# A change to a kernel

A Trainium2 kernel in raw Bass. Each change is traced through the code before it is run; then its result is given, and at the end why.

## The inputs

The reference program's inputs, by name, type and shape:

~~~text
L0_attn_x: float32 [4, 1024, 128]
L0_attn_wq: float32 [128, 128]
L0_attn_wk: float32 [128, 128]
L0_attn_wv: float32 [128, 128]
L0_attn_wo_w: float32 [128, 128]
L0_attn_wo_b: float32 [128]
L0_ffn_gate_w: float32 [128, 8]
L0_ffn_gate_b: float32 [8]
L0_ffn_w1: float32 [8, 128, 512]
L0_ffn_b1: float32 [8, 512]
L0_ffn_w2: float32 [8, 512, 128]
L0_ffn_b2: float32 [8, 128]
L1_attn_Wq: float32 [128, 128]
L1_attn_Wk: float32 [128, 128]
L1_attn_Wv: float32 [128, 128]
L1_attn_Wo: float32 [128, 128]
L1_ffn_w_gate: float32 [352, 128]
L1_ffn_w_up: float32 [352, 128]
L1_ffn_w_down: float32 [128, 352]
~~~

## The kernel

This version passes the check below. Parts that the changes do not touch are left out, as marked.

~~~python
import math
from contextlib import ExitStack
import concourse.bass as bass
from concourse import mybir
P = 128
HALF = 512
TH = HALF // P
DK = 8
G = 4
NG = 4
T = 8
NH = 2
E, FC = 8, 4
BLK = 16
FP4_STEPS = 12
STEPS = [[(0, g, qh, kt) for g in range(NG) for qh in range(NH) for kt in range(T)],
         [(1, g, qh, kt) for g in range(NG) for qh in range(NH) for kt in range(TH * (qh + 1))]]
QUADS = [[(layer, g, qt, kh) for g in range(NG) for qt in range(T)
          for kh in range(NH if layer == 0 else 1 + qt // TH)] for layer in range(2)]
QPG = [len(q) // NG for q in QUADS]
UNITS = [(e, th, fc) for e in range(E) for th in range(NH) for fc in range(FC)]
EARLY = QPG[0] + 3
class Plan:
    def __init__(self, a, b, ahead, quad_slots, lead=0, gap=0, unit_slots=0, ahead_at=0, free_at=0,
                 ffn_at=0, every=1):
        self.a, self.b, self.ahead, self.ffn_at, self.every = a, b, ahead, ffn_at, every
        self.place = [0, 0]
        self.slots = []
        steps = [None] * lead + (STEPS[0] if a else []) + (STEPS[1] if b else []) + [None] * gap
        for i, s in enumerate(steps):
            self.slot(i)["step"] = s
        quads = ((QUADS[0][EARLY:] if a else []) + (QUADS[1] if b else [])
                 + (QUADS[0][:EARLY] if ahead else []))
        assert len(quads) == len(quad_slots)
        if a:
            for u in range(len(UNITS)):
                i = u * unit_slots // len(UNITS)
                self.slot(i)["m1"].append(("unit", u))
                self.slot(i + 1)["y"] = u
        for q, i in zip(quads, quad_slots):
            self.slot(i)["quad"] = q
            layer, g, qt, kh = q
            if qt == T - 1 and kh == NH - 1:
                self.slot(i)["combine"] = (layer, g)
                self.put(i + 1, ("mtr", layer, g))
        n = None
        for i, s in enumerate(steps):
            if s is None:
                continue
            layer, g, qh, kt = s
            self.slot(i + 1)["pv"] = s
            if kt == (T if layer == 0 else TH * (qh + 1)) - 1:
                self.slot(i + 1)["out"] = (layer, g, qh)
                at = self.put(i + 2, ("fin", layer, g, qh))
                if g == NG - 1 and qh == NH - 1:
                    at = max(self.put(at + 1, ("of", layer, i_)) for i_ in range(NH))
                    for i_ in range(NH):
                        self.put(at + 1, ("fp", layer, i_))
        if b:
            self.prepare(1, 0, 0)
        if ahead:
            self.prepare(0, ahead_at, free_at)
        self.number()
    def slot(self, i):
        while len(self.slots) <= i:
            self.slots.append(dict(step=None, pv=None, out=None, quad=None, combine=None, y=None,
                                   m1=[], m2=[], dve=[], sp=[], small=[[] for _ in range(4)]))
        return self.slots[i]
    def put(self, i, event):
        while True:
            s = self.slot(i)
            if event[0] in ("fin", "mtr") or len(s["m1"]) + len(s["m2"]) < 2:
                s["m2"].append(event)
                return i
            i += 1
    def chain(self, layer, i, steps, every=1):
        place = max(self.place[layer], 4 * i)
        at = []
        for e in steps:
            self.slot(place // 4)["small"][place % 4].append(e)
            at.append(place // 4)
            place += every
        self.place[layer] = place
        return at
    def prepare(self, layer, at, free):
        i = self.chain(layer, at, [("stats", layer, t) for t in range(0, T, 2)] + [("means", layer, t) for t in range(0, T, TH)]
                       + [("var", layer)])[-1]
        self.slot(i)["dve"].append(("stat", layer))
        i = self.chain(layer, i + 1, [("norm", layer, t) for t in range(0, T, 2)])[-1]
        for h in range(NH):
            i = self.put(i + 1, ("xT", layer, h))
        first = i
        for q in range(2):
            for h in range(NH):
                for part in (("a", "b") if layer == 0 else ("",)):
                    i = self.put(i + self.every if part != "b" else i, ("pj", layer, q, h, part))
                self.slot(i + 1)["dve"].append(("parts", layer, q, h))
            self.slot(i + 2)["sp"].append(("store", layer, q))
            self.slot(max(i + 3, free))["sp"].append(("load", layer, q))
        if layer == 0:
            i = self.put(i + 1, ("lg",))
            at = self.chain(layer, i + 1, [("best", t) for t in range(0, T, 2)] + [("which", t) for t in range(0, T, 2)]
                            + [("diff",)])[-1]
            self.slot(at)["dve"].append(("gates",))
            at = self.chain(layer, at + 1, [("soft", 0), ("soft", 1), ("soft", 2), ("hits",), ("weigh",), ("cw",)])[-1]
            i2 = max(at, free + 4)
            for h in range(NH):
                i2 = self.put(i2 + 1, ("cT", h))
        i = max(i, free)
        for h in range(NH):
            i = self.put(i + 1, ("v", layer, h))
        if layer == 1:
            for h in range(NH):
                j = self.chain(layer, max(first, self.ffn_at), [("xq", h, k) for k in range(FP4_STEPS)])[-1]
                i = self.put(max(i, j) + 1, ("xqT", h))
            for t in range(T):
                i = self.put(i + 1, ("gu", t, 0))
                i = self.put(i + 1, ("gu", t, 1))
                at = self.chain(layer, i + 1, [("hq", t, k) for k in range(FP4_STEPS)], self.every)
                j = self.put(at[-1] + 1, ("turn", t))
                j = self.put(j + 1, ("down", t))
                i = max(i, at[3])
    def number(self):
        self.misc, self.steps, self.quads, self.outs, self.fins, self.mtrs = {}, {}, {}, {}, {}, {}
        self.combines, self.parts, self.masks, self.at = {}, {}, {}, {}
        for i, s in enumerate(self.slots):
            for e in s["m1"] + s["m2"] + s["dve"] + s["sp"]:
                self.at[e] = i
            for e in s["m1"] + s["m2"]:
                self.misc[e] = len(self.misc)
                if e[0] == "fin":
                    self.fins[e[1:]] = len(self.fins)
                if e[0] == "mtr":
                    self.mtrs[e[1:]] = len(self.mtrs)
            for d, key in ((self.steps, "step"), (self.quads, "quad"), (self.outs, "out"), (self.combines, "combine")):
                if s[key] is not None:
                    d[s[key]] = len(d)
            if s["step"] is not None and s["step"][0] == 1 and s["step"][3] // TH == s["step"][2]:
                self.masks[s["step"]] = len(self.masks)
            for e in s["dve"]:
                if e[0] == "parts":
                    self.parts[e[1:]] = len(self.parts)
MAIN = list(range(len(QUADS[0]) - EARLY + len(QUADS[1])))
PRE = Plan(False, False, True, quad_slots=list(range(22, 22 + EARLY)))
FIRST = Plan(True, False, True, quad_slots=MAIN[:len(QUADS[0]) - EARLY] + list(range(70, 70 + EARLY)), gap=34,
             unit_slots=78, ahead_at=30, free_at=65)
MID = Plan(True, True, True, quad_slots=MAIN + list(range(93, 93 + EARLY)), unit_slots=108, ahead_at=50, free_at=68,
           every=2)
NEAR = Plan(True, True, False, quad_slots=MAIN, unit_slots=108, every=2)
LAST = Plan(False, True, False, quad_slots=list(range(15, 15 + 48)), lead=30, ffn_at=9)
def two_layer_block(nc, x, wqa0, wqb0, wka0, wkb0, wv0, wo0, gate_w, gate_b, w1, b1, w2, b2wo,
                    wq1, wk1, wv1, wo1, wg, wu, wd, rope_c, rope_s, ident_d, diag_d, expert_d, out,
                    scratch):
    f32, bf16, u32 = mybir.dt.float32, mybir.dt.bfloat16, mybir.dt.uint32
    f32, bf16, u32 = mybir.dt.float32, mybir.dt.bfloat16, mybir.dt.uint32
    ALU, ACT, X = mybir.AluOpType, mybir.ActivationFunctionType, mybir.AxisListType.X
    B, S, D = x.shape
    H = NG * G
    F = w1.shape[2]
    F1 = wg.shape[0]
    FH = F1 // 2
    FC1 = -(-F1 // P)
    FL = F1 - (FC1 - 1) * P
    SCALE = 1.0 / math.sqrt(DK)
    EPS = 1e-5
    VW = 16
    OW = 32
    MROW = 6 * DK
    ROWS = MROW + 2
    NEG = -1e30
    ctx = ExitStack()
    with ctx:
        def sb(name, shape, dt=f32):
            return ctx.enter_context(nc.sbuf_tensor(name, shape, dt))
        def ps(name, width):
            return ctx.enter_context(nc.psum_tensor(name, [P, width], f32))
        batch_sems = []
        def sem(name, body=True):
            s = ctx.enter_context(nc.semaphore(name))
            if body:
                batch_sems.append(s)
            return s
        names = ["wqa0", "wqb0", "wka0", "wkb0", "wv0", "wo0", "wq1", "wk1", "wv1", "wo1"]
        W = {n: sb("s_" + n, [P, D]) for n in names}
        gw = sb("gw", [P, E])
        gb = sb("gb", [P, E])
        b1s = sb("b1s", [P, E * FC])
        b2s = sb("b2s", [E + 1, D])
        rc = sb("rc", [P, S])
        rs = sb("rs", [P, S])
        ident = sb("ident", [P, P])
        diag = sb("diag", [P, HALF])
        expert = sb("expert", [P, E])
        wgT = sb("wgT", [P, F1])
        wuT = sb("wuT", [P, F1])
# ... lines 196 to 210 left out
        rb = sb("rb", [P, 2, HALF])
        parts = sb("parts", [P, 2, 3, S], bf16)
        QX = [sb(f"QX{i}", [P, H // 2, S], bf16) for i in range(2)]
        KX = [sb(f"KX{i}", [P, H // 2, S], bf16) for i in range(2)]
        VX = [sb(f"VX{i}", [P, T, H * VW]) for i in range(2)]
        PR = sb("PR", [P, 2, G * HALF])
# ... lines 217 to 227 left out
        topi = sb("topi", [P, T, 8], u32)
        topf = sb("topf", [P, T, 2])
        dv = sb("dv", [P, T])
        ev = sb("ev", [P, T])
        ev1 = sb("ev1", [P, T])
        p1 = sb("p1", [P, T])
        p2 = sb("p2", [P, T])
        hit1 = sb("hit1", [P, T, E])
        hit2 = sb("hit2", [P, T, E])
        cw = sb("cw", [P, T, E])
        cw_n = sb("cw_n", [P, T, E + 1])
        cT = sb("cT", [E + 1, S])
        th = sb("th", [P, FH])
        hs = sb("hs", [P, F1])
        yq = sb("yq", [P, HALF])
        bq = sb("bq", [P, HALF])
        hq = sb("hq", [P, F1])
        NB = (2 * FC1 * D + F1) // BLK
        am = sb("am", [P, NB])
        sc = sb("sc", [P, NB])
        ri = sb("ri", [P, NB])
        xqT = sb("xqT", [P, S])
        hqT = sb("hqT", [P, FC1, P])
        pE = ps("pE", 2 * HALF)
        pM = ps("pM", 2 * HALF)
        pO = ps("pO", HALF)
        pX = [ps(f"pX{i}", HALF) for i in range(2)]
        pY = ps("pY", HALF)
        s_w = sem("s_w", False)
        s_clr = sem("s_clr", False)
        s_pre = sem("s_pre", False)
        s_wq = sem("s_wq", False)
        s_wt = sem("s_wt", False)
        s_we = sem("s_we", False)
        s_dve0 = sem("s_dve0", False)
        s_x = sem("s_x")
        s_xc = sem("s_xc")
        s_xa = sem("s_xa")
        s_ew = sem("s_ew")
        s_out = sem("s_out")
        s_var = sem("s_var")
        s_rstd = sem("s_rstd")
        s_xn = sem("s_xn")
        s_sum = sem("s_sum")
        s_hi = sem("s_hi")
        s_rem = sem("s_rem")
        s_mid = sem("s_mid")
        s_lo = sem("s_lo")
        s_scr = sem("s_scr")
        s_op = sem("s_op")
        s_dv = sem("s_dv")
        s_ev = sem("s_ev")
        s_cw = sem("s_cw")
        s_sc = sem("s_sc")
        s_ex = sem("s_ex")
        s_dm = sem("s_dm")
        s_pv = sem("s_pv")
        s_mx = sem("s_mx")
        s_mr = sem("s_mr")
        s_ng = sem("s_ng")
        s_row = sem("s_row")
        s_oT = sem("s_oT")
        s_mb = sem("s_mb")
        s_mf = [sem(f"s_mf{i}") for i in range(2)]
        s_hu = sem("s_hu")
        s_yf = sem("s_yf")
        s_th = sem("s_th")
        s_hq = sem("s_hq")
        s_xq = sem("s_xq")
        s_dve = sem("s_dve")
        def operand(t, h, lo, hi, rows):
            r = 64 * (h % 2)
            return t[r:r + rows, h // 2, lo:hi]
        x_v = x.rearrange("b (t p) d -> b p t d", p=P)
        out_v = out.rearrange("b (t p) d -> b p t d", p=P)
        set_rows = [[scratch[layer, q].rearrange("(p o) j r n -> o (j r) p n", o=2) for q in range(2)]
                    for layer in range(2)]
        PARTS = ((0, 0, 1, 1, 0, 2), (0, 1, 0, 1, 2, 0))
        o_up, o_dn, o_end = FC1 * D, 2 * FC1 * D, 2 * FC1 * D + F1
        PRf = PR[:, :, :].rearrange("p a n -> p (a n)")
        raw, raw_y, raw_b = PRf[:, 0:o_end], PRf[:, o_end:2 * o_end], PRf[:, 2 * o_end:3 * o_end]
        loads = [(W[n][:, :], a) for n, a in zip(names, (wqa0, wqb0, wka0, wkb0, wv0, wo0, wq1, wk1, wv1, wo1))]
        loads += [(gw[:, :], gate_w), (gb[:, :], gate_b), (b1s[:, :], b1), (b2s[:, :], b2wo),
                  (rc[:, :], rope_c), (rs[:, :], rope_s), (ident[:, :], ident_d),
                  (diag[:, :], diag_d), (expert[:, :], expert_d)]
        for o, w in ((0, wg), (o_up, wu)):
            for c in range(FC1):
                n = min(P, F1 - P * c)
                loads.append((raw[0:n, o + D * c:o + D * c + D], w[P * c:P * c + n, :]))
        loads.append((raw[:, o_dn:o_end], wd))
        def expert_load(e):
            return ((w1r[:, e % 2, :], w1[e]), (w2r[:, e % 2, :, :], w2[e].rearrange("(c p) d -> p c d", p=P)))
        loads += [*expert_load(0), *expert_load(1)]
        LOADED = 16 * len(loads)
        def copy(dst, src):
            return nc.scalar.activation(dst, src, ACT.Copy)
        def mm(dst, lhsT, rhs, start=True, stop=True, **kw):
            return nc.tensor.matmul(dst, lhsT, rhs, start=start, stop=stop, **kw)
        def turn(dst, src):
            return nc.tensor.transpose(dst, src, ident[0:src.shape[0], 0:src.shape[0]])
        v = nc.vector
        links, dve_sem = [0], [s_dve0]
        def link(ins):
            links[0] += 1
            ins.then_inc(dve_sem[0], 1)
            nc.vector.wait_ge(dve_sem[0], links[0])
        def fp4_step(k, src, y, bb, dd, n):
            nb = n // BLK
            K = 2.0 ** 22 + 1.0
            M = 1.5 * 2.0 ** 22
            blocks = lambda t: t.rearrange("p (n k) -> p n k", k=BLK)
            wide = lambda t: t[:, 0:nb].rearrange("p (n o) -> p n o", o=1).to_broadcast([P, nb, BLK])
            if k == 0:
                return v.tensor_reduce(am[:, 0:nb], blocks(src), axis=X, op=ALU.max, apply_absolute_value=True)
            if k == 1:
                return v.tensor_scalar(sc[:, 0:nb], am[:, 0:nb], 1.0 / 6.0, 1e-12, ALU.mult, ALU.max)
# ... lines 344 to 362 left out
        with nc.Block() as block:
            @block.sync
            def _(sp):
                sp.wait_ge(s_clr, 1)
                for dst, src in loads:
                    sp.dma_start(dst, src).then_inc(s_w, 16)
            @block.gpsimd
            def _(pool):
                nc.gpsimd.memset(raw, 0.0).then_inc(s_clr, 1)
                nc.gpsimd.memset(minus_half[:, :], -0.5).then_inc(s_pre, 1)
                nc.gpsimd.memset(cw_n[:, :, :], 1.0).then_inc(s_pre, 1)
                for i in range(2):
                    nc.gpsimd.memset(VX[i][:, :, :], 0.0).then_inc(s_pre, 1)
                    nc.gpsimd.memset(KX[i][:, :, :], 1.0).then_inc(s_pre, 1)
                nc.gpsimd.memset(mparts[1][:, :, :], NEG).then_inc(s_pre, 1)
                pool.wait_ge(s_pre, 7)
                for i in range(2):
                    ones = VX[i][:, :, :].rearrange("p t (h w) -> p (t h) w", w=VW)[:, :, DK:DK + 1]
                    nc.gpsimd.memset(ones, 1.0).then_inc(s_pre, 1)
            @block.scalar
            def _(act):
                act.wait_ge(s_wt, 1)
                copy(wgT[:, :], pE[:, 0:F1]).then_inc(s_we, 1)
                act.wait_ge(s_wt, 2)
                copy(wuT[:, :], pM[:, 0:F1]).then_inc(s_we, 1)
                act.wait_ge(s_wt, 3)
                copy(wdT[:, 0:FC1 - 1, :], pO[:, 0:(FC1 - 1) * P]).then_inc(s_we, 1)
                copy(wdT[0:FL, FC1 - 1, :], pO[0:FL, (FC1 - 1) * P:FC1 * P]).then_inc(s_we, 1)
                act.wait_ge(s_w, LOADED)
                act.wait_ge(s_pre, 9)
            @block.tensor
            def _(pe):
# ... lines 395 to 398 left out
                        n = min(P, F1 - P * c)
                        last = turn(dst[:, P * c:P * c + n], raw[0:n, o + D * c:o + D * c + D])
                    last.then_inc(s_wt, 1)
                for c in range(FC1):
                    n = min(P, F1 - P * c)
                    last = turn(pO[0:n, P * c:P * c + P], raw[:, o_dn + P * c:o_dn + P * c + n])
                last.then_inc(s_wt, 1)
                pe.wait_ge(s_we, 4)
                pe.wait_ge(s_pre, 9)
            @block.vector
            def _(dve):
                dve.wait_ge(s_w, LOADED)
                for k in range(FP4_STEPS - 1):
                    link(fp4_step(k, raw, raw_y, raw_b, raw, o_end))
                fp4_step(FP4_STEPS - 1, raw, raw_y, raw_b, raw, o_end).then_inc(s_wq, 1)
                dve.wait_ge(s_we, 4)
                link(v.memset(pO[:, :], 0.0))
                dve.wait_ge(s_pre, 9)
        def body(plan, x_next, out_prev):
            misc, fills = plan.misc, len(plan.misc)
            n_a = len(STEPS[0]) if plan.a else 0
            mx_a = len(QUADS[0]) - EARLY if plan.a else 0
            loaded = {layer: k + 1 for k, layer in enumerate([1] * plan.b + [0] * plan.ahead)}
            group = {}
            for k, key in enumerate(plan.mtrs):
                group[key] = k
            def filled(e):
                return misc[e] + 1
            def read(e):
                return s_mf[misc[e] % 2], misc[e] // 2 + 1
            def events(s):
                return [(misc[e], e) for e in s["m2"]]
            with nc.Block() as block:
                @block.sync
                def _(sp):
                    if plan.ahead:
                        if plan.a:
                            sp.wait_ge(s_xc, 1)
                        sp.dma_start(x_in[:, :, :], x_next).then_inc(s_x, 16)
                    for s in plan.slots:
                        for e in s["sp"]:
                            layer = e[1]
                            if e[0] == "store":
                                q = e[2]
                                for a, s_part in enumerate((s_hi, s_mid, s_lo)):
                                    sp.wait_ge(s_part, plan.parts[layer, q, NH - 1] + 1)
                                    for j in range(6):
                                        if PARTS[q][j] == a:
                                            sp.dma_start(scratch[layer, q, :, j], parts[:, q, a, :]).then_inc(s_scr, 16)
                            else:
                                q = e[2]
                                sp.wait_ge(s_scr, 96 * (2 * loaded[layer] - 1 + q))
                                if layer == 0 and plan.a:
                                    sp.wait_ge(s_sc, 4 * n_a)
                                    sp.wait_ge(s_mx, 4 * mx_a)
                                for o in range(2):
                                    sp.dma_start((QX, KX)[q][layer][64 * o:64 * o + MROW, :, :],
                                                 set_rows[layer][q][o]).then_inc(s_op, 16)
                        for k, e in events(s):
                            if e[0] == "mtr":
                                layer, g = e[1:]
                                sp.wait_ge(*read(e))
                                if layer == 0 and g == 0 and plan.a:
                                    sp.wait_ge(s_sc, 4 * n_a)
                                for j in range(G):
                                    h = G * g + j
                                    for a in range(2):
                                        r = 64 * (h % 2) + MROW + a
                                        sp.dma_start(QX[layer][r:r + 1, h // 2, :].rearrange("o (q n) -> o q n", n=P),
                                                     mT[T * j:T * j + T, a, :]).then_inc(s_row, 16)
                        if s["y"] is not None and (s["y"] + 1) % (NH * FC) == 0:
                            e = s["y"] // (NH * FC)
                            sp.wait_ge(s_hu, s["y"] + 1)
                            if e < E - 1:
                                sp.wait_ge(s_mb, filled(("unit", s["y"] + 1)))
                            for dst, src in expert_load((e + 2) % E):
                                sp.dma_start(dst, src).then_inc(s_ew, 16)
                    if plan.b:
                        sp.wait_ge(*read(max([("fp", 1, NH - 1), ("down", T - 1)], key=misc.get)))
                        sp.dma_start(out_prev, x_b[:, :, :]).then_inc(s_out, 16)
                        sp.wait_ge(s_out, 16)
                    if plan.a:
                        sp.wait_ge(s_ew, 32 * E)
                    sp.wait_ge(s_scr, 192 * len(loaded))
                    sp.wait_ge(s_op, 64 * len(loaded))
                    if group:
                        sp.wait_ge(s_row, 128 * len(group))
                @block.gpsimd
                def _(pool):
                    stats_done = 0
                    waiting = []
                    for i, s in enumerate(plan.slots):
                        for n, layer, q, h in waiting:
                            pool.wait_ge(s_mid, n + 1)
                            if layer == 1:
                                pool.wait_ge(*read(("pj", 1, q, h, "")))
                            nc.gpsimd.tensor_tensor(parts[:, q, 2, HALF * h:HALF * h + HALF], rb[:, n % 2, :],
                                                    parts[:, q, 1, HALF * h:HALF * h + HALF],
                                                    ALU.subtract).then_inc(s_lo, 1)
                        waiting = []
                        for e in s["dve"]:
                            if e[0] == "stat":
                                stats_done += 1
                                pool.wait_ge(s_var, stats_done)
                                nc.gpsimd.tensor_tensor(rstd[:, :], var[:, :], minus_half[:, :],
                                                        ALU.pow).then_inc(s_rstd, 1)
                            if e[0] == "parts":
                                _, layer, q, h = e
                                n = plan.parts[layer, q, h]
                                waiting.append((n, layer, q, h))
                                if layer == 0:
                                    pool.wait_ge(s_hi, n + 1)
                                    nc.gpsimd.tensor_tensor(rb[:, n % 2, :], ra[:, n % 2, :],
                                                            parts[:, q, 0, HALF * h:HALF * h + HALF],
                                                            ALU.subtract).then_inc(s_rem, 1)
                        for k, e in events(s):
                            if e[0] == "pj" and e[4] == "b":
                                n = plan.parts[e[1:4]]
                                pool.wait_ge(*read(e[:4] + ("a",)))
                                pool.wait_ge(*read(e))
                                nc.gpsimd.tensor_tensor(ra[:, n % 2, :], ra[:, n % 2, :], rb[:, n % 2, :],
                                                        ALU.add).then_inc(s_sum, 1)
                        if s["step"] in plan.masks:
                            layer, g, qh, kt = s["step"]
                            n = plan.steps[s["step"]]
                            off = P * (kt - TH * qh)
                            pool.wait_ge(s_ex, 4 * (n + 1))
                            blk = PR[:, n % 2, :].rearrange("p (j n) -> p j n", j=G)[:, :, off:off + P]
                            nc.gpsimd.affine_select(out=blk, in_=blk, compare_op=ALU.is_ge, fill=0.0, base=0,
                                                    pattern=[[0, G], [1, P]], channel_multiplier=-1).then_inc(s_dm, 1)
                @block.scalar
                def _(act):
                    if plan.a:
                        copy(xnT_a[:, :], xnT[:, :]).then_inc(s_xa, 1)
                    def exps(s, js):
                        if s["step"] is None:
                            return
                        layer, g, qh, kt = s["step"]
                        n = plan.steps[s["step"]]
                        off = 0 if layer == 0 else max(0, P * (kt - TH * qh))
                        if n >= 2:
                            act.wait_ge(s_pv, n - 1)
                        for j in js:
                            k = 4 * n + j
                            act.wait_ge(s_sc, k + 1)
                            bank = HALF * (k % 2)
                            nc.scalar.activation(PR[:, n % 2, HALF * j + off:HALF * j + HALF],
                                                 pE[:, bank + off:bank + HALF], ACT.Exp,
                                                 scale=SCALE).then_inc(s_ex, 1)
                    for i, s in enumerate(plan.slots):
                        exps(s, (0, 1))
                        for e in s["m1"]:
                            u = e[1]
                            ex, _, fc = UNITS[u]
                            k = misc[e]
                            act.wait_ge(s_mb, k + 1)
                            if u >= 2:
                                act.wait_ge(s_hu, u - 1)
                            nc.scalar.activation(hid[u % 2][:, :], pX[k % 2][:, :], ACT.Relu,
                                                 bias=b1s[:, FC * ex + fc:FC * ex + fc + 1]).then_inc(s_mf[k % 2], 1)
                        if s["out"] is not None:
                            k = plan.outs[s["out"]]
                            act.wait_ge(s_pv, plan.steps[s["pv"]] + 1)
                            if k >= 2:
                                act.wait_ge(s_mb, filled(("fin",) + list(plan.outs)[k - 2]))
                            copy(oT[k % 2][:, :], pO[:, :]).then_inc(s_oT, 1)
                        for e in s["dve"]:
                            if e[0] == "parts":
                                _, layer, q, h = e
                                n = plan.parts[layer, q, h]
                                half = slice(HALF * h, HALF * h + HALF)
                                if layer == 0:
                                    if plan.b:
                                        act.wait_ge(s_scr, 192)
                                    act.wait_ge(s_sum, n + 1 - (2 * NH if plan.b else 0))
                                    copy(parts[:, q, 0, half], ra[:, n % 2, :]).then_inc(s_hi, 1)
                                else:
                                    act.wait_ge(*read(("pj", 1, q, h, "")))
                                    copy(parts[:, q, 1, half], rb[:, n % 2, :]).then_inc(s_mid, 1)
                        exps(s, (2, 3))
                        for k, e in events(s):
                            if e[0] == "xT":
                                act.wait_ge(s_mb, k + 1)
                                copy(xnT[:, HALF * e[2]:HALF * e[2] + HALF], pX[k % 2][:, :]).then_inc(s_mf[k % 2], 1)
                            if e[0] == "pj" and e[1] == 1:
                                _, layer, q, h, _ = e
                                act.wait_ge(s_mb, k + 1)
                                copy(parts[:, q, 0, HALF * h:HALF * h + HALF], pX[k % 2][:, :]).then_inc(s_hi, 1)
                            if e[0] == "v":
                                act.wait_ge(s_mb, k + 1)
                                _, layer, h = e
                                if layer == 0 and plan.a:
                                    act.wait_ge(s_pv, n_a)
                                dst = VX[layer][:, TH * h:TH * h + TH, :].rearrange("p t (h w) -> p (t h) w", w=VW)
                                copy(dst[:, :, 0:DK], pX[k % 2][:, :].rearrange("p (u w) -> p u w", w=DK)).then_inc(s_mf[k % 2], 1)
                            if e[0] == "cT":
                                act.wait_ge(s_mb, k + 1)
                                copy(cT[:, HALF * e[1]:HALF * e[1] + HALF], pX[k % 2][0:E + 1, :]).then_inc(s_mf[k % 2], 1)
                            if e[0] == "xqT":
                                act.wait_ge(s_mb, k + 1)
                                copy(xqT[:, HALF * e[1]:HALF * e[1] + HALF], pX[k % 2][:, :]).then_inc(s_mf[k % 2], 1)
                            if e[0] == "gu":
                                act.wait_ge(s_mb, k + 1)
                                nc.scalar.activation(th[:, :], pX[k % 2][:, 0:FH], ACT.Tanh, scale=0.5).then_inc(s_th, 1)
                            if e[0] == "turn":
                                act.wait_ge(s_mb, k + 1)
                                copy(hqT[:, 0:FC1 - 1, :], pX[k % 2][:, 0:(FC1 - 1) * P])
                                copy(hqT[0:FL, FC1 - 1, :], pX[k % 2][0:FL, (FC1 - 1) * P:FC1 * P]).then_inc(s_mf[k % 2], 1)
                            if e[0] == "of":
                                act.wait_ge(s_mb, k + 1)
                                copy(ofT[:, HALF * e[2]:HALF * e[2] + HALF], pX[k % 2][:, :]).then_inc(s_mf[k % 2], 1)
                        for e in s["dve"]:
                            if e[0] == "parts" and e[1] == 0:
                                _, layer, q, h = e
                                n = plan.parts[layer, q, h]
                                act.wait_ge(s_rem, n + 1 - (2 * NH if plan.b else 0))
                                copy(parts[:, q, 1, HALF * h:HALF * h + HALF], rb[:, n % 2, :]).then_inc(s_mid, 1)
                            if e[0] == "gates":
                                act.wait_ge(s_dv, 1)
                                nc.scalar.activation(ev[:, :], dv[:, :], ACT.Exp).then_inc(s_ev, 1)
                @block.tensor
                def _(pe):
                    def score(s, j):
                        layer, g, qh, kt = s["step"]
                        n = plan.steps[s["step"]]
                        off = 0 if layer == 0 else max(0, P * (kt - TH * qh))
                        h, k = G * g + j, 4 * n + j
                        if k >= 2:
                            pe.wait_ge(s_ex, k - 1)
                        bank = HALF * (k % 2)
                        mm(pE[:, bank + off:bank + HALF], operand(KX[layer], h, P * kt, P * kt + P, ROWS),
                           operand(QX[layer], h, HALF * qh + off, HALF * qh + HALF, ROWS)).then_inc(s_sc, 1)
                    def quad_pair(s, pair):
# ... lines 632 to 635 left out
                        if pair == 0 and s["quad"] == QUADS[layer][0]:
                            pe.wait_ge(s_op, 64 * loaded[layer])
                        for j in (2 * pair, 2 * pair + 1):
                            k = 4 * i + j
                            if k >= 2:
                                pe.wait_ge(s_mr, k - 1)
                            h = G * g + j
                            w = HALF if layer == 0 else min(HALF, P * (qt + 1) - HALF * kh)
                            bank = HALF * (k % 2)
                            mm(pM[:, bank:bank + w], operand(QX[layer], h, P * qt, P * qt + P, MROW),
                               operand(KX[layer], h, HALF * kh, HALF * kh + w, MROW)).then_inc(s_mx, 1)
                    def project(k, w, h):
                        return mm(pX[k % 2][:, :], w[:, :], xnT[:, HALF * h:HALF * h + HALF])
                    normed = 0
                    for s in plan.slots:
# ... lines 651 to 672 left out
                        if s["pv"] is not None:
                            layer, g, qh, kt = s["pv"]
                            n = plan.steps[s["pv"]]
                            lastk = T - 1 if layer == 0 else TH * (qh + 1) - 1
                            off = 0 if layer == 0 else max(0, P * (kt - TH * qh))
                            pe.wait_ge(s_ex, 4 * (n + 1))
                            if s["pv"] in plan.masks:
# ... lines 680 to 682 left out
                            for j in range(G):
                                h = G * g + j
                                last = mm(pO[OW * j:OW * j + VW, off:HALF], VX[layer][:, kt, VW * h:VW * h + VW],
                                          PR[:, n % 2, HALF * j + off:HALF * j + HALF],
                                          start=kt == 0, stop=kt == lastk, skip_group_check=True)
                            last.then_inc(s_pv, 1)
                        if s["step"] is not None:
# ... lines 690 to 692 left out
                        if s["y"] is not None:
# ... lines 694 to 698 left out
                            for t in range(TH):
                                last = mm(pY[:, P * t:P * t + P], hid[u % 2][:, P * t:P * t + P], w2r[:, ex % 2, fc, :],
                                          start=fc == 0 and t == 0, stop=fc == FC - 1, skip_group_check=True)
                            last.then_inc(s_hu, 1)
                        for k, e in events(s):
                            if k >= 2:
                                pe.wait_ge(s_mf[k % 2], k // 2)
                            if e[0] in ("pj", "v", "lg"):
                                for h in range(NH) if e[0] == "lg" else [e[3 if e[0] == "pj" else 2]]:
                                    pe.wait_ge(*read(("xT", 0 if e[0] == "lg" else e[1], h)))
                            elif e[0] != "xT" and k >= 1:
                                pe.wait_ge(s_mf[(k - 1) % 2], (k + 1) // 2)
                            if e[0] == "xT":
                                for t in range(TH):
                                    normed += 1
                                    pe.wait_ge(s_xn, normed)
                                    last = turn(pX[k % 2][:, P * t:P * t + P], xn[:, TH * e[2] + t, :])
                            if e[0] == "pj":
                                _, layer, q, h, part = e
                                last = project(k, W["w" + "qk"[q] + part + str(layer)], h)
                            if e[0] == "lg":
                                for t in range(T):
# ... lines 721 to 771 left out
                def _(dve):
# ... lines 773 to 779 left out
                    def maxima(s, js):
# ... lines 781 to 783 left out
                        for j in js:
                            k = 4 * plan.quads[s["quad"]] + j
                            w = HALF if layer == 0 else min(HALF, P * (qt + 1) - HALF * kh)
                            dst = mparts[layer][:, T * j + qt, kh:kh + 1]
                            bank = HALF * (k % 2)
# ... lines 789 to 791 left out
                            if layer == 0 or P * (qt + 1) > HALF * (kh + 1):
                                v.tensor_reduce(dst, pM[:, bank:bank + w], axis=X, op=ALU.max).then_inc(s_mr, 1)
                            else:
                                v.tensor_tensor_reduce(out=junk[k % 2][:, 0:w], in0=pM[:, bank:bank + w],
                                                       in1=diag[:, HALF - w:HALF], scale=1.0, scalar=NEG,
                                                       op0=ALU.add, op1=ALU.max, accum_out=dst).then_inc(s_mr, 1)
                    def flat(t, i):
                        return t[:, TH * i:TH * i + TH, :].rearrange("p t d -> p (t d)")
                    def own():
                        if links[0]:
                            dve.wait_ge(s_dve, links[0])
                    def count(ins):
                        links[0] += 1
                        ins.then_inc(s_dve, 1)
                    def small_step(e):
# ... lines 807 to 821 left out
                        if kind == "norm":
                            dve.wait_ge(s_rstd, loaded[e[1]])
                            if e[1] == 0 and t0 == 0 and plan.b:
                                dve.wait_ge(s_mb, filled(("xqT", NH - 1)))
# ... lines 826 to 863 left out
                        if kind == "xq":
# ... lines 865 to 871 left out
                            if k == FP4_STEPS - 1:
                                ins.then_inc(s_xq, 1)
                            else:
                                count(ins)
                        if kind == "hq":
# ... lines 877 to 881 left out
                            if k == FP4_STEPS - 1:
                                ins.then_inc(s_hq, 1)
                            else:
                                count(ins)
                    for s in plan.slots:
# ... lines 887 to 893 left out
                        if s["combine"] is not None:
                            dve.wait_ge(s_mr, 4 * (plan.quads[s["quad"]] + 1))
                            v.tensor_reduce(mneg[:, :], mparts[s["combine"][0]][:, :, :], axis=X, op=ALU.max,
                                            negate=True).then_inc(s_ng, 1)
                            dve.wait_ge(s_ng, plan.combines[s["combine"]] + 1)
                        if s["y"] is not None and s["y"] % FC == FC - 1:
# ... lines 900 to 908 left out
                        for k, e in events(s):
                            if e[0] == "pj":
                                _, layer, q, h, part = e
                                n = plan.parts[layer, q, h]
                                half = slice(HALF * h, HALF * h + HALF)
                                dve.wait_ge(s_mb, k + 1)
                                if n >= 2:
                                    dve.wait_ge(s_lo, n - 1)
                                if part == "a":
                                    v.tensor_tensor(ra[:, n % 2, :], pX[k % 2][:, :], rc[:, half], ALU.mult).then_inc(s_mf[k % 2], 1)
                                elif part == "b":
                                    v.tensor_tensor(rb[:, n % 2, :], pX[k % 2][:, :], rs[:, half], ALU.mult).then_inc(s_mf[k % 2], 1)
                                else:
                                    dve.wait_ge(s_hi, n + 1)
                                    v.tensor_tensor(rb[:, n % 2, :], pX[k % 2][:, :], parts[:, q, 0, half],
                                                    ALU.subtract).then_inc(s_mf[k % 2], 1)
                            if e[0] == "lg":
# ... lines 926 to 965 left out
        def tokens(view, b):
            return view[bass.ds(b, 1)].rearrange("o p t d -> (o p) t d")
        body(PRE, x_v[0], None)
        body(FIRST, x_v[1], None)
        with nc.Fori(0, B - 2) as b:
            body(MID, tokens(x_v[2:B], b), tokens(out_v, b))
        body(NEAR, None, out_v[B - 2])
        body(LAST, None, out_v[B - 1])
def kernel(**inputs):
# ... lines 975 to 978 left out
    D, S, E = 128, 1024, 8
# ... lines 980 to 1008 left out
    for name, v in arrays.items():
        v = arrays[name] = np.ascontiguousarray(v)
        args.append(nc.dram_tensor("in_" + name, v.shape, mybir.dt.from_np(v.dtype), kind="ExternalInput").ap())
    out = nc.dram_tensor("out_0", a["L0_attn_x"].shape, mybir.dt.float32, kind="ExternalOutput").ap()
    scratch = nc.dram_tensor("scratch", (2, 2, 16, 6, 8, S), mybir.dt.bfloat16, kind="Internal").ap()
    two_layer_block(nc, *args, out, scratch)
    r = run_bass_kernel_spmd(nc, [{"in_" + k: v for k, v in arrays.items()}], core_ids=[0])
    return r.results[0]["out_0"]
~~~

## The check

Each version is built for the chip and then run in the instruction-level simulator with its race detector on. The run must end, and the outputs must be finite and agree with the reference within bounds. A version can fail by a data race, a semaphore race, a deadlock, NaN or inf, wrong values, a read of memory that it has not written, or a refusal by the build. The simulator fills memory that was never written with NaN and refuses most reads of bytes that still belong to an earlier tile.

## Change 1, to the kernel above

~~~diff
--- before.py
+++ after.py
@@ -93,7 +93,7 @@
         for q in range(2):
             for h in range(NH):
                 for part in (("a", "b") if layer == 0 else ("",)):
-                    i = self.put(i + self.every if part != "b" else i, ("pj", layer, q, h, part))
+                    i = self.put(i + (self.every if layer == 0 else 1) if part != "b" else i, ("pj", layer, q, h, part))
                 self.slot(i + 1)["dve"].append(("parts", layer, q, h))
             self.slot(i + 2)["sp"].append(("store", layer, q))
             self.slot(max(i + 3, free))["sp"].append(("load", layer, q))
@@ -144,7 +144,7 @@
 PRE = Plan(False, False, True, quad_slots=list(range(22, 22 + EARLY)))
 FIRST = Plan(True, False, True, quad_slots=MAIN[:len(QUADS[0]) - EARLY] + list(range(70, 70 + EARLY)), gap=34,
              unit_slots=78, ahead_at=30, free_at=65)
-MID = Plan(True, True, True, quad_slots=MAIN + list(range(93, 93 + EARLY)), unit_slots=108, ahead_at=50, free_at=68,
+MID = Plan(True, True, True, quad_slots=MAIN + list(range(93, 93 + EARLY)), unit_slots=108, ahead_at=40, free_at=68,
            every=2)
 NEAR = Plan(True, True, False, quad_slots=MAIN, unit_slots=108, every=2)
 LAST = Plan(False, True, False, quad_slots=list(range(15, 15 + 48)), lead=30, ffn_at=9)
@@ -273,7 +273,7 @@
         s_rem = sem("s_rem")
         s_mid = sem("s_mid")
         s_lo = sem("s_lo")
-        s_scr = sem("s_scr")
+        s_scr = [sem(f"s_scr{i}") for i in range(2)]
         s_op = sem("s_op")
         s_dv = sem("s_dv")
         s_ev = sem("s_ev")
@@ -444,10 +444,10 @@
                                     sp.wait_ge(s_part, plan.parts[layer, q, NH - 1] + 1)
                                     for j in range(6):
                                         if PARTS[q][j] == a:
-                                            sp.dma_start(scratch[layer, q, :, j], parts[:, q, a, :]).then_inc(s_scr, 16)
+                                            sp.dma_start(scratch[layer, q, :, j], parts[:, q, a, :]).then_inc(s_scr[q], 16)
                             else:
                                 q = e[2]
-                                sp.wait_ge(s_scr, 96 * (2 * loaded[layer] - 1 + q))
+                                sp.wait_ge(s_scr[q], 96 * loaded[layer])
                                 if layer == 0 and plan.a:
                                     sp.wait_ge(s_sc, 4 * n_a)
                                     sp.wait_ge(s_mx, 4 * mx_a)
@@ -479,7 +479,8 @@
                         sp.wait_ge(s_out, 16)
                     if plan.a:
                         sp.wait_ge(s_ew, 32 * E)
-                    sp.wait_ge(s_scr, 192 * len(loaded))
+                    for q in range(2):
+                        sp.wait_ge(s_scr[q], 96 * len(loaded))
                     sp.wait_ge(s_op, 64 * len(loaded))
                     if group:
                         sp.wait_ge(s_row, 128 * len(group))
@@ -569,7 +570,7 @@
                                 half = slice(HALF * h, HALF * h + HALF)
                                 if layer == 0:
                                     if plan.b:
-                                        act.wait_ge(s_scr, 192)
+                                        act.wait_ge(s_scr[q], 96)
                                     act.wait_ge(s_sum, n + 1 - (2 * NH if plan.b else 0))
                                     copy(parts[:, q, 0, half], ra[:, n % 2, :]).then_inc(s_hi, 1)
                                 else:
~~~

### Trace

1. The hunks in order.
 - `prepare`: layer 1 `pj` spacing becomes 1 where `every` was 2 (MID, NEAR). Layer 0 spacing stays. This shifts slots and `misc` numbers, hence `pX` parity.
 - MID `ahead_at` 50 to 40: layer 0 preparation (`x_in`, `xn`, `xnT`, `parts`, `ra`, `rb`) starts ten slots earlier.
 - `s_scr` becomes two semaphores, indexed by q.
 - Store increments `s_scr[q]`; load waits `96 * loaded[layer]`.
 - The closing waits become 96 per layer on each q.
 - ScalarE's guard on layer 0 `parts` waits `s_scr[q] >= 96`, formerly the total of 192.

2. MID layer 1 slots. The chain has 4 stats, 2 means, 1 var: places 0 to 6, last slot 1. Norms take places 8 to 11, slot 2. `xT` goes to 3 and 4. `pj` now goes to 5, 6, 7, 8. Units sit at `u * 108 // 64` = 0, 1, 3, 5, 6, 8, 10, so slot 5 holds one unit plus one `pj`, which meets the cap of two. Parts land at 6, 7, 8, 9. Store q0 is at 8, load q0 at 9, store q1 at 10, load q1 at 11. LAST already runs layer 1 at spacing 1, but MID is traced for itself below.

3. Does the tighter spacing overwrite `rb[:, n % 2, :]`? For n = 2 (slot 7) VectorE runs `dve.wait_ge(s_lo, n - 1)`, i.e. 1. Pool issues lo for n = 0 at the head of slot 7, after `s_mid >= 1` and `read(pj)`. ScalarE issued that mid copy in slot 6, in its first `dve` loop. Nothing there needs n = 2, so there is no cycle. For n = 3, `s_lo >= 2` comes from Pool at slot 8. No Pool mask wait intervenes, since masks belong to layer 1 steps, slot 64 onward.

4. Is `pX` released too soon? ScalarE writes `parts[:, q, 0]` from `pX` and raises `s_hi`. VectorE waits `s_hi >= n + 1`, subtracts, and only then raises `s_mf`. TensorE refills after `s_mf[k % 2] >= k // 2`. Both readers are covered, and the two engines are never in the bank together. The formula follows the new k.

5. Rest of layer 1: `v` at 9 and 10 (slot 9 has a `fin`, slot 10 a unit, both under the cap). The `xq` chains end at slots 6 and 9, so `xqT` falls at 11 and 12. `gu` starts near 13. Each next `gu` follows `at[3]`, the slot of the fourth `hq` step, so it still comes after that step in VectorE order. The `fp4_step` and `hq` bodies are partly left out; the placement rule between them is unchanged.

6. Layer 0 at 40: stats to var in slots 40 and 41, norms in 42 (places 168 to 171), `xT` from 43, `pj` from about 46, pushed later where slots are full. Can the norms destroy `xn` of layer 1? The first one waits `dve.wait_ge(s_mb, filled(("xqT", NH - 1)))`, an event of slot 12. `xnT` is rewritten by ScalarE after `s_mb` of layer 0's `xT`; the PSUM and TensorE pages of the Trainium skill have matmuls complete in program order, so layer 1's `pj` and `v` reads are over. `xnT_a` was copied by ScalarE at the start of the body.

7. `x_in` is loaded at the start of the body after `s_xc`; the stats' own wait is in left-out lines, but it is a semaphore matter and not one of slot numbers as far as printed. `rstd` for layer 0 is written by Pool after `s_var`, which VectorE raises after its layer 1 norms were issued; the finer wait is in the left-out `small_step`.

8. Does early layer 0 overwrite live attention operands? Loads into `QX[0]`, `KX[0]` are at `max(i + 3, 68)` and wait `s_sc >= 256` and `s_mx >= 4 * 45 = 180`, all old-layer-0 reads. `v` starts after 68 and waits `s_pv >= 64`. `cT` starts at `free + 4` = 72 or later. Layer 0's `out` is at 64, `fin` 65, `of` from 66, `fp` from about 67, so TensorE's bias reads precede the `cT` transposes. These floors did not move.

9. `parts` guard. Could the weaker ScalarE wait let layer 0 q overwrite bytes a layer 1 store still reads? Stores of q read only `parts[:, q, ...]`, six DMAs, 6 * 16 = 96 on `s_scr[q]`. All six must finish for 96, since no other increment is possible yet: the first layer 0 store of q waits `s_hi >= plan.parts[0, q, 1] + 1`, raised after both ScalarE waits for that q. Mid follows hi on ScalarE through `s_rem`; lo on Pool follows `s_mid`. All three planes are guarded.

10. Load waits. Layer 1: 96 on `s_scr[q]`, before any layer 0 store in SP order. Layer 0: 192 = 96 + 96, the full total of that semaphore. The DMA page warns that increments of several DMAs in flight mix; here every wait equals all increments issued so far, so the mix is harmless. With both q stores outstanding before the load at 68, the former total-based 288 could be met by a mixture; the split removes that. PRE and FIRST have `loaded[0] = 1`, wait 96; NEAR and LAST likewise for layer 1. End waits: 192 in MID, 96 elsewhere.

11. Numbering: layer 1 parts at slots 6 to 9 take n = 0 to 3; layer 0 takes 4 to 7. Then `s_sum >= n + 1 - 4` gives 1 to 4, as does `s_rem`. `s_hi` order agrees, as the ranges do not interleave.

12. Is there a cycle in layer 0? `a` and `b` at i, sum on Pool at i, hi, rem, mid at i + 1, lo at i + 2, next `a` at i + 2 or later needing lo of n - 2. Acyclic. Pool's mask waits begin at slot 64, now mostly after the projection. Should a full slot push `b` later, parts follow the returned i.

13. `s_op >= 64` for layer 1 quads is at slot 45; layer 0 loads need `s_sc >= 256`, reached after TensorE passes it, so no foreign increment meets it. One extra semaphore is taken, and `sem` registers both in `batch_sems`. No printed use of the old scalar `s_scr` is left.

14. The riskiest access is ScalarE's hi copy into `parts` for layer 0, closed by `act.wait_ge(s_scr[q], 96)` together with the six stores per q. The remaining doubt lies in left-out VectorE and TensorE waits under the denser schedule. The forecast is a pass.

Verdict before the run: it passes the check (chance of passing: 85 in 100).

### Result

The version passed the check.

## Why change 1 passed

A near version failed with a semaphore race:

~~~text
SemaphoreRace: SP (I-5080) waits for semaphore $120 s_scr >= 288, which can be met by SP (I-5048) (incremented it to 208), SP (I-5049) (incremented it to 224), SP (I-5050) (incremented it to 240), SP (I-5052) (incremented it to 256), SP (I-5053) (incremented it to 272), SP (I-5055) (incremented it to 288) and also by SP (I-5066) (incremented it to 304), SP (I-5067) (incremented it to 320), SP (I-5068) (incremented it to 336), SP (I-5070) (incremented it to 352), SP (I-5071) (incremented it to 368), SP (I-5073) (incremented it to 384): on hardware the wait may pass after either.
~~~

From that version to this one:

~~~diff
--- before.py
+++ after.py
@@ -94,5 +94,5 @@
             for h in range(NH):
                 for part in (("a", "b") if layer == 0 else ("",)):
-                    i = self.put(i + self.every if part != "b" else i, ("pj", layer, q, h, part))
+                    i = self.put(i + (self.every if layer == 0 else 1) if part != "b" else i, ("pj", layer, q, h, part))
                 self.slot(i + 1)["dve"].append(("parts", layer, q, h))
             self.slot(i + 2)["sp"].append(("store", layer, q))
@@ -274,5 +274,5 @@
         s_mid = sem("s_mid")
         s_lo = sem("s_lo")
-        s_scr = sem("s_scr")
+        s_scr = [sem(f"s_scr{i}") for i in range(2)]
         s_op = sem("s_op")
         s_dv = sem("s_dv")
@@ -445,8 +445,8 @@
                                     for j in range(6):
                                         if PARTS[q][j] == a:
-                                            sp.dma_start(scratch[layer, q, :, j], parts[:, q, a, :]).then_inc(s_scr, 16)
+                                            sp.dma_start(scratch[layer, q, :, j], parts[:, q, a, :]).then_inc(s_scr[q], 16)
                             else:
                                 q = e[2]
-                                sp.wait_ge(s_scr, 96 * (2 * loaded[layer] - 1 + q))
+                                sp.wait_ge(s_scr[q], 96 * loaded[layer])
                                 if layer == 0 and plan.a:
                                     sp.wait_ge(s_sc, 4 * n_a)
@@ -480,5 +480,6 @@
                     if plan.a:
                         sp.wait_ge(s_ew, 32 * E)
-                    sp.wait_ge(s_scr, 192 * len(loaded))
+                    for q in range(2):
+                        sp.wait_ge(s_scr[q], 96 * len(loaded))
                     sp.wait_ge(s_op, 64 * len(loaded))
                     if group:
@@ -570,5 +571,5 @@
                                 if layer == 0:
                                     if plan.b:
-                                        act.wait_ge(s_scr, 192)
+                                        act.wait_ge(s_scr[q], 96)
                                     act.wait_ge(s_sum, n + 1 - (2 * NH if plan.b else 0))
                                     copy(parts[:, q, 0, half], ra[:, n % 2, :]).then_inc(s_hi, 1)
~~~

The easiest place to break is the load of layer 0 in MID. `self.slot(max(i + 3, free))` holds it at slot 68 or later, so with the preparation at `ahead_at=40` all twelve layer 0 stores, six for each q, are issued on SP before the first load waits.

The near version shows what happens with one counter. After layer 1's 192, the q 0 stores carry `s_scr` to 208 up to 288 and the q 1 stores to 304 up to 384. The wait for 96 * (2 * 2 - 1 + 0) = 288 could be met by increments of either group, and the message says so. The rule comes from that message. The Trainium skill's DMA page supports it: increments of DMAs in flight on one semaphore mix, so a count short of their total does not say which data landed.

Here stores use `.then_inc(s_scr[q], 16)` and the load waits `sp.wait_ge(s_scr[q], 96 * loaded[layer])`. For layer 0 that is 192, every increment of that semaphore in the batch, so q 1 stores cannot contribute.

ScalarE's `act.wait_ge(s_scr[q], 96)` means all six layer 1 stores of that q. Later ones cannot start first, as they need `s_hi` counts raised after this wait. The closing waits ask for each semaphore's full count.

On a chip. No chip run of this version is shown, and a pass in the simulator leaves that open.

The trace in hindsight. The forecast was right. Step 10 decided it: it named the old 288, the mixture of q 0 and q 1 increments before the load at slot 68, and the split that removes it. Step 9 closed the new ScalarE guard with six stores of 16 each.

Recounted: 4 * 45 = 180, 4 * 64 = 256, layer 1 `pj` at slots 5 to 8, stores at 8 and 10, loads at 9 and 11.

Steps 5 and 7 leaned on left-out VectorE lines, and step 12's "now mostly after the projection" was not counted. The pass settles, for the simulator, the doubt over left-out waits under the denser schedule.

To carry over. When a schedule change lets two groups of DMA stores be in flight together at the wait for the first, check that each wait asks for every increment its semaphore can have received by then, save those ordered after the increments it counts, or that each group has its own semaphore.
